# A change to a kernel

A Trainium2 kernel in raw Bass. Each change is traced through the code before it is run; then its result is given, and at the end why.

## The inputs

From the reference program:

~~~python
kernel_name = 'mk_xattn_seq_d4_seqx_r4_0dc8f4'
~~~

The reference program's inputs, by name, type and shape:

~~~text
x: float32 [2, 1024, 256]
ctx_768: float32 [2, 64, 192]
mask_BxS_bf0: bool [2, 1024]
mask_BxS2_bf0: bool [2, 64]
mask_BxS2_if1: int32 [2, 64]
L0_xattn_ln1_w: float32 [256]
L0_xattn_ln1_b: float32 [256]
L0_xattn_qkv_w: float32 [256, 768]
L0_xattn_qkv_b: float32 [768]
L0_xattn_proj_w: float32 [256, 256]
L0_xattn_proj_b: float32 [256]
L0_xattn_ln2_w: float32 [256]
L0_xattn_ln2_b: float32 [256]
L0_xattn_q_w: float32 [256, 256]
L0_xattn_q_b: float32 [256]
L0_xattn_k_w: float32 [192, 256]
L0_xattn_k_b: float32 [256]
L0_xattn_v_w: float32 [192, 256]
L0_xattn_v_b: float32 [256]
L0_xattn_out_w: float32 [256, 256]
L0_xattn_out_b: float32 [256]
L0_xattn_ln3_w: float32 [256]
L0_xattn_ln3_b: float32 [256]
L0_xattn_mlp1_w: float32 [256, 1024]
L0_xattn_mlp1_b: float32 [1024]
L0_xattn_mlp2_w: float32 [1024, 256]
L0_xattn_mlp2_b: float32 [256]
L1_xattn_W_proj: float32 [192, 256]
L1_xattn_b_proj: float32 [256]
L1_xattn_g_state: float32 [256]
L1_xattn_beta_state: float32 [256]
L1_xattn_g_input: float32 [256]
L1_xattn_beta_input: float32 [256]
L1_xattn_g_out: float32 [256]
L1_xattn_beta_out: float32 [256]
L1_xattn_W_u: float32 [512, 256]
L1_xattn_b_u: float32 [256]
L1_xattn_W_r: float32 [512, 256]
L1_xattn_b_r: float32 [256]
L1_xattn_W_n: float32 [512, 256]
L1_xattn_b_n: float32 [256]
L2_xattn_ln1_g: float32 [256]
L2_xattn_ln1_b: float32 [256]
L2_xattn_ln2_g: float32 [256]
L2_xattn_ln2_b: float32 [256]
L2_xattn_ln3_g: float32 [256]
L2_xattn_ln3_b: float32 [256]
L2_xattn_sa_wq: float32 [256, 1024]
L2_xattn_sa_wk: float32 [256, 1024]
L2_xattn_sa_wv: float32 [256, 1024]
L2_xattn_sa_wo: float32 [1024, 256]
L2_xattn_sa_bo: float32 [256]
L2_xattn_ca_wq: float32 [256, 1024]
L2_xattn_ca_wk: float32 [192, 1024]
L2_xattn_ca_wv: float32 [192, 1024]
L2_xattn_ca_wo: float32 [1024, 256]
L2_xattn_ca_bo: float32 [256]
L2_xattn_ff_w1: float32 [256, 2048]
L2_xattn_ff_b1: float32 [2048]
L2_xattn_ff_w2: float32 [1024, 256]
L2_xattn_ff_b2: float32 [256]
L3_xattn_Wq: float32 [256, 2048]
L3_xattn_Wk: float32 [192, 2048]
L3_xattn_Wv: float32 [192, 2048]
L3_xattn_Wo: float32 [2048, 256]
L3_xattn_gamma: float32 [256]
L3_xattn_beta: float32 [256]
~~~

## The kernel

This version passes the check below. Parts that the changes do not touch are left out, as marked.

~~~python
import numpy as np
import concourse.bass as bass
from concourse import mybir
from contextlib import ExitStack
ALU = mybir.AluOpType
ACT = mybir.ActivationFunctionType
AX = mybir.AxisListType
F32 = mybir.dt.float32
F32R = mybir.dt.float32r
BF16 = mybir.dt.bfloat16
ds = bass.ds
P = 128
B, T, C = 2, 1024, 256
# ... lines 14 to 16 left out
TB = T // P
EPS = 1e-5
MASKED = -1e30
class Steps:
    def __init__(self, sem, names):
        self.sem, self.names, self.next = sem, names, 0
        assert len(set(names)) == len(names)
    def value(self, name, turn=0):
        return turn * len(self.names) + (self.names.index(name) + 1)
# ... lines 26 to 44 left out
def part_attention0(nc, e, A, small):
    with ExitStack() as ctx:
        sb = lambda n, s, d=F32: ctx.enter_context(nc.sbuf_tensor(n, s, d))
        sem = lambda n: ctx.enter_context(nc.semaphore(n))
        G, STACKS, KEPT, RING, PARTS = 8, 3, 4, 3, 4
# ... lines 50 to 66 left out
        parts = [sb(f"qk_parts{i}", [P, 3, 512], BF16) for i in range(PARTS)]
# ... lines 68 to 73 left out
        top_parts = [sb(f"top_parts{i}", [32, 3, P], BF16) for i in range(2)]
# ... lines 75 to 89 left out
        s1_made, s1_free, top_split, top_out, top_in = (
            sem(n) for n in ("s1_made", "s1_free", "top_split", "top_out", "top_in"))
        s2_made, exp_made, pv_made, raw_made, turned, inverted, sa_made = (
            sem(n) for n in ("s2_made", "exp_made", "pv_made", "raw_made", "turned", "inverted", "sa_made"))
# ... lines 94 to 97 left out
        value_of = [VALUES.index((half, kt)) for half, kt, _ in UNITS]
# ... lines 99 to 103 left out
        FRONT = front_units()
# ... lines 105 to 113 left out
        def _(sp):
            def load(n):
                q, k, done = qs[n % STACKS], ks[n % STACKS], stack_in[n % STACKS]
                if n >= STACKS:
                    sp.wait_ge(s2_made, N2 * (n - STACKS + 1))
# ... lines 119 to 122 left out
                for i, (of_q, of_k) in enumerate(PRODUCTS):
                    for stack, w, part in ((q, 0, of_q), (k, 1, of_k)):
                        sp.dma_start(stack[16 * i:16 * i + 16], e.qk_dram[w, n, part].rearrange(
                            "(j d) t -> d j t", j=4)).then_inc(done, 16)
                sp.dma_start(k[99:100], e.mask_dram[n // 4:n // 4 + 1]).then_inc(done, 16)
            def tops(n):
                sp.wait_ge(top_split, 4 * (n + 1))
                sp.dma_start(e.top_dram[n % 2].rearrange("s r q -> r s q"), top_parts[n % 2][:]).then_inc(top_out, 16)
                sp.wait_ge(top_out, 16 * (n + 1))
                sp.dma_start(qs[n % STACKS][96:99], e.top_dram[n % 2].rearrange("s (j t) q -> s j (t q)", j=4)
                             ).then_inc(top_in, 16)
            def store(f):
                w, fc, cols = weights_of(FRONT[f])
                u, b = qk_of[f], FRONT[f][3] // 2
                sp.wait_ge(low_made, u + 1)
                for half in range(2):
                    sp.dma_start(e.qk_dram[w, 4 * b + 2 * fc + half, :, :, cols.start - b * T:cols.stop - b * T].rearrange(
                        "s f t -> f s t"), parts[u % PARTS][64 * half:64 * half + 64, :, :]).then_inc(stored[u % PARTS], 16)
# ... lines 141 to 191 left out
        def _(pool):
            def clear(n):
                pool.wait_ge(s2_made, N2 * (n - STACKS + 1))
                pool.memset(qs[n % STACKS][96:99], 0.0).then_inc(rows_cleared, 1)
            def split(n):
                f, rest, parts = top[n % 2], top_rest[n % 2], top_parts[n % 2]
                pool.wait_ge(s1_free, N1 * (n + 1))
                if n >= 2:
                    pool.wait_ge(top_out, 16 * (n - 1))
                pool.tensor_copy(parts[:, 0, :], f).then_inc(top_split, 1)
                pool.wait_ge(top_split, 4 * n + 1)
                pool.tensor_tensor(out=rest, in0=f, in1=parts[:, 0, :], op=ALU.subtract).then_inc(top_split, 1)
                pool.wait_ge(top_split, 4 * n + 2)
                pool.tensor_copy(parts[:, 1, :], rest).then_inc(top_split, 1)
                pool.wait_ge(top_split, 4 * n + 3)
                pool.tensor_tensor(out=parts[:, 2, :], in0=rest, in1=parts[:, 1, :],
                                   op=ALU.subtract).then_inc(top_split, 1)
            def low(f):
                u = qk_of[f]
                pool.wait_ge(mid_made, u + 1)
                pool.tensor_tensor(out=parts[u % PARTS][:, 2, :], in0=rest[u % PARTS], in1=parts[u % PARTS][:, 1, :],
# ... lines 213 to 236 left out
            split(0)
            for n in range(1, G):
                split(n)
# ... lines 240 to 251 left out
        def _(te):
            def tops(i):
# ... lines 254 to 261 left out
                if step == N1 - 1:
                    te.wait_ge(s1_free, i)
# ... lines 264 to 266 left out
                if i >= 2:
                    te.wait_ge(s1_free, i - 1)
# ... lines 269 to 280 left out
            def unit(u):
# ... lines 282 to 296 left out
                ins.then_inc(s2_made, 1)
# ... lines 298 to 307 left out
            def turn(n, half):
                te.wait_ge(raw_made, 2 * n + half + 1)
                for i in range(4):
                    ins = te.transpose(o[:, i * P:(i + 1) * P], raw[:, i * P:(i + 1) * P], e.ident[:])
                ins.then_inc(turned, 1)
            def front(f):
# ... lines 314 to 324 left out
                elif unit[0] == "Q":
                    w, fc, cols = weights_of(unit)
                    te.wait_ge(front_kept, FRONT.index(("T", 2 * unit[3] + 1)) + 1)
                    for k in range(KC):
                        ins = te.matmul(dst[:], qkv_w[:, k, w * C + fc * P:w * C + (fc + 1) * P], hT[:, k, cols],
# ... lines 330 to 383 left out
            for u in range(ALL):
# ... lines 385 to 388 left out
                for n, half in turns_after(u, TURN):
                    turn(n, half)
# ... lines 391 to 393 left out
        def _(dve):
            def tops(i):
# ... lines 396 to 398 left out
                if step == N1 - 1:
                    if n >= 2:
                        dve.wait_ge(top_split, 4 * (n - 1))
                    dve.tensor_scalar(top[n % 2], src[0:32, 0:P], -1.0, None, ALU.mult).then_inc(s1_free, 1)
# ... lines 403 to 405 left out
                if len(heads) == 1:
                    dve.tensor_reduce(row_max[:, heads[0], t:t + 1], src[:, 0:(t + 1) * P], AX.X,
                                      ALU.max).then_inc(s1_free, 1)
                else:
                    rows = src[:, 0:len(heads) * pitch].rearrange("p (j k) -> p j k", k=pitch)[:, :, 0:(t + 1) * P]
                    dve.tensor_reduce(row_max[:, heads[0]:heads[-1] + 1, t], rows, AX.X, ALU.max).then_inc(s1_free, 1)
# ... lines 412 to 438 left out
            def rest_of(f):
                w, fc, cols = weights_of(FRONT[f])
# ... lines 441 to 444 left out
                dve.scalar_tensor_tensor(out=rest[u % PARTS], in0=banks[f % 4][:],
                                         scalar=qkv_b[:, 2 * w + fc:2 * w + fc + 1], in1=parts[u % PARTS][:, 0, :],
# ... lines 447 to 480 left out
        def _(act):
            def keep(f):
# ... lines 483 to 488 left out
                elif unit[0] == "Q":
                    w, fc, cols = weights_of(unit)
# ... lines 491 to 494 left out
                    ins = act.activation(parts[u % PARTS][:, 0, :], src[:], ACT.Identity,
# ... lines 496 to 503 left out
            def mid(f):
                u = qk_of[f]
                act.wait_ge(rest_made, u + 1)
                act.activation(parts[u % PARTS][:, 1, :], rest[u % PARTS], ACT.Identity).then_inc(mid_made, 1)
# ... lines 508 to 551 left out
            for u in range(ALL):
                if u < G * N2:
# ... lines 554 to 557 left out
                    act.wait_ge(s2_made, u + 1)
                    if at >= KEPT:
                        act.wait_ge(pv_made, at - KEPT + 1)
                    elif u == 0:
# ... lines 562 to 568 left out
def part_project0(nc, e, A):
    with ExitStack() as ctx:
        sb = lambda n, s, d=F32: ctx.enter_context(nc.sbuf_tensor(n, s, d))
        sem = lambda n: ctx.enter_context(nc.semaphore(n))
# ... lines 573 to 576 left out
        turned, kept, made, added = (sem(f"prj_{n}") for n in ("turned", "kept", "made", "added"))
# ... lines 578 to 581 left out
        def _(sp):
            for done, loads in zip(e.chain_in, e.large):
                for dst, src in loads:
                    sp.dma_start(dst, src).then_inc(done, 16)
# ... lines 586 to 595 left out
        def _(te):
            def turn(u):
                if u >= 2:
                    te.wait_ge(kept, u - 1)
                for c in range(KC):
                    for i in range(2):
                        ins = te.transpose(tp[u % 2][:, (2 * c + i) * P:(2 * c + i + 1) * P],
                                           e.sa[:, 2 * u + i, c * P:(c + 1) * P], e.ident[:])
                ins.then_inc(turned, 1)
            turn(0)
            for u in range(N):
                if u + 1 < N:
                    turn(u + 1)
                te.wait_ge(kept, u + 1)
# ... lines 610 to 617 left out
        def _(act):
            for u in range(N):
# ... lines 620 to 625 left out
                ins.then_inc(kept, 1)
# ... lines 627 to 648 left out
    def __init__(self, nc, ctx, label, te, dve, act, pool, bias_columns, xc=None):
        self.nc = nc
        sem = lambda n: ctx.enter_context(nc.semaphore(n))
        self.te, self.dve, self.act, self.pool = (
            [Steps(sem(f"{label}_{name}{s}"), [n for n in order if s == (name == "vector") or
                                               not n.endswith(".turned_kept")]) for s in range(B)]
            for name, order in (("tensor", te), ("vector", dve), ("scalar", act), ("gpsimd", pool)))
# ... lines 656 to 670 left out
        sem = lambda n: ctx.enter_context(nc.semaphore(n))
# ... lines 672 to 683 left out
def after(engine, steps, name, turn):
    engine.wait_ge(steps.sem, steps.value(name, turn))
def after_spare(dve, ch, s, name, turn, steps=None):
    after(dve, (steps or ch.dve)[s], name, turn)
# ... lines 688 to 691 left out
def norm_vector(dve, ch, name, i, source, before=None, scaled=False, streams=range(B)):
# ... lines 693 to 719 left out
def scaled_vector(dve, ch, name, i, source, gain, bias, dst, done):
# ... lines 721 to 727 left out
    for s in range(B):
# ... lines 729 to 732 left out
        ins.then_inc(ch.dve[s].sem, ch.dve[s].one(done))
# ... lines 734 to 755 left out
def add_bias(te, ch, dst, c0, stop=True):
# ... lines 757 to 763 left out
def turn_step(te, ch, e, i, name, s, bank=0):
# ... lines 765 to 772 left out
def scores_tensor(te, ch, e, name, i, lhs, lhs_ready, m, cols, bias, turn, rows_later=None):
    for s in range(B):
        if s == 0:
            turn(0)
        after(te, ch.act[s], lhs_ready, i)
        for t in range(2):
            for c0 in range(0, cols, 512):
                dst = ch.ps[s][:, t * cols + c0:t * cols + c0 + 512]
# ... lines 781 to 783 left out
                if bias is not None and rows_later is None:
                    ins = add_bias(te, ch, dst, bias + s * cols + c0)
            if rows_later is None:
                ins.then_inc(ch.te[s].sem, ch.te[s].one(f"{name}.scores{t}"))
            if s == 0 and t == 0:
                turn(1)
    if rows_later is not None:
        te.wait_ge(ch.rows_made, rows_later)
        for s in range(B):
            for t in range(2):
                for c0 in range(0, cols, 512):
                    ins = add_bias(te, ch, ch.ps[s][:, t * cols + c0:t * cols + c0 + 512], bias + s * cols + c0)
                ins.then_inc(ch.te[s].sem, ch.te[s].one(f"{name}.scores{t}"))
def cross_tensor(te, ch, e, name, i, vw, cols, out_bias):
    def turn(s):
        for t in range(2):
            after(te, ch.pool[s], f"{name}.probs{t}", i)
            for c in range(cols // P):
                ins = te.transpose(ch.ps[s][:, c * 256 + t * P:c * 256 + (t + 1) * P],
                                   scores_of(ch, s, cols)[:, t, c * P:(c + 1) * P], e.ident[:])
        ins.then_inc(ch.te[s].sem, ch.te[s].one(f"{name}.turned"))
    turn(0)
    for s in range(B):
        after(te, (ch.act, ch.dve)[s][s], f"{name}.turned_kept", i)
        for t in range(2):
            dst = ch.ps[s][:, t * C:(t + 1) * C]
            for c in range(cols // P):
                ins = te.matmul(dst, ch.pT[s][:, c, t * P:(t + 1) * P], vw[:, s, c, :],
                                start=c == 0, stop=c == cols // P - 1 and out_bias is None)
# ... lines 813 to 816 left out
            elif s == 0:
                turn(1)
def scores_of(ch, s, cols):
    return ch.scores[s][:].rearrange("p t n -> p (t n)")[:, 0:2 * cols].rearrange("p (t n) -> p t n", t=2)
# ... lines 821 to 823 left out
def cross_vector(dve, ch, name, i, cols):
    heads = cols // S2
    by_head = lambda ap: ap.rearrange("p (h k) -> p h k", k=S2)
    sc = lambda s, t: by_head(scores_of(ch, s, cols)[:, t])
# ... lines 828 to 835 left out
    for s in range(B):
        for t in range(2):
            src, top = by_head(ch.ps[s][:, t * cols:(t + 1) * cols]), ch.top[s][:, t, 0:heads]
# ... lines 839 to 848 left out
    dve.tensor_copy(ch.pT[1][:, 0:cols // P, :].rearrange("p c n -> p (c n)"), ch.ps[1][:, 0:2 * cols]).then_inc(
# ... lines 850 to 852 left out
def cross_scalar(act, ch, name, i, cols):
    for s in range(B):
        for t in range(2):
            after(act, ch.dve[s], f"{name}.less{t}", i)
            sc = scores_of(ch, s, cols)[:, t]
            act.activation(sc, sc, ACT.Exp).then_inc(ch.act[s].sem, ch.act[s].one(f"{name}.exp{t}"))
    after(act, ch.te[0], f"{name}.turned", i)
    for half in (slice(0, cols // 256), slice(cols // 256, cols // P)):
# ... lines 861 to 863 left out
def cross_gpsimd(pool, ch, name, i, cols):
    heads = cols // S2
    for s in range(B):
        for t in range(2):
            after(pool, ch.dve[s], f"{name}.inverse{t}", i)
            sc = scores_of(ch, s, cols)[:, t].rearrange("p (h k) -> p h k", k=S2)
# ... lines 870 to 876 left out
def chain_loads0(nc, e, A, sb):
# ... lines 878 to 884 left out
    cols = {"ln2_g": "L0_xattn_ln2_w", "ln2_b": "L0_xattn_ln2_b", "ln3_g": "L0_xattn_ln3_w", "ln3_b": "L0_xattn_ln3_b",
# ... lines 886 to 889 left out
    for n, src in cols.items():
# ... lines 891 to 898 left out
def part_chain0(nc, e, A):
    with ExitStack() as ctx:
# ... lines 901 to 906 left out
        act_steps = ["n2.hT", "ca.qT", *cross_scalar_steps("ca"), "ca.vT", "n3.hT", "mlp.gelu",
                     "x.T", "n4.hT", "rt.exp", "rt.kept", "n5.hT",
# ... lines 909 to 926 left out
        sem = lambda n: ctx.enter_context(nc.semaphore(n))
# ... lines 928 to 933 left out
        n7_stats_made, n7_moments_made, n7_shifted, n7_rstd_made, n7_h_made, n7_turned, n7_kept = (
            sem(f"n7_{n}") for n in ("stats_made", "moments_made", "shifted", "rstd_made", "h_made", "turned", "kept"))
# ... lines 936 to 942 left out
        def _(te):
# ... lines 944 to 966 left out
            def cross(i, first):
                def turn(s):
                    for t in range(2):
                        after(te, ch.pool[s], f"ca.probs{t}", i)
                        for c in range(8):
                            ins = te.transpose(ch.ps[s][:, c * 256 + t * P:c * 256 + (t + 1) * P],
                                               ch.scores[s][:, t, c * P:(c + 1) * P], e.ident[:])
                    ins.then_inc(ch.te[s].sem, ch.te[s].one("ca.turned"))
# ... lines 975 to 988 left out
                turn(0)
                values(0)
                turn(1)
# ... lines 992 to 996 left out
            def emit(i, first, last):
# ... lines 998 to 1023 left out
                def routed(s):
                    after(te, ch.act[s], "rt.kept", i)
# ... lines 1026 to 1060 left out
                for s in range(B):
                    after(te, ch.act[s], "mlp.gelu", i)
                    for t in range(2):
# ... lines 1064 to 1069 left out
                        elif s == 1:
# ... lines 1071 to 1177 left out
        def _(act):
# ... lines 1179 to 1189 left out
            def emit(i, first, last):
# ... lines 1191 to 1216 left out
                def routing_kept(s):
                    after(act, ch.te[s], "rt.turned", i)
                    act.activation(rpT[s][:], ch.ps[s][0:S2, 1024:1024 + 256], ACT.Identity).then_inc(
                        *one(s, "rt.kept"))
# ... lines 1221 to 1298 left out
def part_attention2(nc, e, A):
    with ExitStack() as ctx:
        sb = lambda n, s, d=F32: ctx.enter_context(nc.sbuf_tensor(n, s, d))
        sem = lambda n: ctx.enter_context(nc.semaphore(n))
        two = range(2)
        PAIRS, U, KEPT, SLOTS, CHUNKS, RING, GROUP = 16, 16, 5, 5, 4, 3, 4
        S1 = 32
        w = [e.sa_w0, e.sa_w1] + [[sb(f"sa_w{n}{i}", [P, KC, 256]) for n in "qkv"] for i in range(2, CHUNKS)]
        wo_w, wo_brep = e.wide, sb("wo_brep", [P, C])
        aT = sb("aT2", [P, SLOTS, T])
        qf, kf = [sb(f"q_full{i}", [P, T]) for i in two], [sb(f"k_full{i}", [P, T]) for i in two]
        qr, kr = sb("q_round", [P, T], F32R), sb("k_round", [P, T], F32R)
        v = [sb(f"v_pair{i}", [P, TB, P]) for i in two]
        probs = [sb(f"pr{i}", [P, 2, 512]) for i in range(KEPT)]
        total = [sb(f"total{h}", [P, 2, 512]) for h in two]
        rden, raw = e.spare, [e.vcol[:].rearrange("p b c d -> p (b c d)"), e.o_w[:].rearrange("p k c -> p (k c)")]
        vec, LATE, TURNS_LATE = e.w0.vec, 2, 4
        last_x = lambda s: e.x[:, TILES - 4 + 2 * s:TILES - 2 + 2 * s, :]
        late_h = aT[:, 3:5, :].rearrange("p a (t c) -> p (a t) c", c=C)
        late_bank = lambda q: ring[q % 2]
        n6_stats, n6_moments, n6_rstd = sb("n6_stats", [P, 4, 6]), sb("n6_moments", [P, 4, 2]), sb("n6_rstd", [P, 4])
        n7_stats, n7_moments, n7_rstd = sb("l7_stats", [P, TB, 6]), sb("l7_moments", [P, TB, 2]), sb("l7_rstd", [P, TB])
        power = sb("l7_power", [P, TB])
        part_max, row_max = sb("pmax", [P, 2, TB, 2]), sb("rmax", [P, 2, TB])
        top, top_rest = sb("top2", [16, P]), sb("top2_rest", [16, P])
        top_parts = [sb(f"top2_parts{i}", [16, 3, P], BF16) for i in two]
        shift = [sb(f"shift{i}", [P, T], BF16) for i in two]
        picks = sb("picks", [P, P], BF16)
        ring = [ctx.enter_context(nc.psum_tensor(f"ring2_{i}", [P, 512], F32)) for i in range(RING)]
        s2 = [ctx.enter_context(nc.psum_tensor(f"sc{i}", [P, 2, 512], F32)) for i in two]
        o = ctx.enter_context(nc.psum_tensor("o2", [P, 512], F32))
        w_in, wo_in = [e.sa_w0_in] + [sem(f"sa_w_in{i}") for i in range(1, CHUNKS)], sem("wo_in")
        rows_set, shift_set = sem("rows_set2"), sem("shift_set")
# ... lines 1332 to 1338 stand in the diff
        cand_less, cand_gated, mixed, power_set = (sem(n) for n in ("cand_less", "cand_gated", "mixed_late", "power_set2"))
        n6_stats_made, n6_moments_made, n6_shifted, n6_rstd_made, n6_h_made, finished = (
            sem(f"n6_{n}") for n in ("stats_made", "moments_made", "shifted", "rstd_made", "h_made", "finished"))
        n7_stats_made, n7_moments_made, n7_shifted, n7_rstd_made, late_h_made, late_turned, late_kept = (
            sem(f"l7_{n}") for n in ("stats_made", "moments_made", "shifted", "rstd_made", "h_made", "turned", "kept"))
        head = (slice(0, 64), slice(64, P))
        halves = (slice(0, 512), slice(512, T))
        DEN_AT = 1
        LAG = 2
        turns = []
        for n in range(PAIRS + 1):
            for u in range(U if n < PAIRS else DEN_AT + 1):
                turns += [("unit", n, u)] if n < PAIRS else []
                turns += [("sum", n, 0)] if u == 8 + DEN_AT else [("sum", n - 1, 1)] if u == DEN_AT and n else []
        turn_at = {step: i for i, step in enumerate(turns)}
        order_of = lambda n, u: turn_at["unit", n, u]
        den_order = lambda n, h: turn_at["sum", n, h]
        block = ctx.enter_context(nc.Block())
        BEHIND_SCORES = {3: 3, 4: 2, 5: 2, 6: 2, 7: 2, 8: 2, 9: 2, 10: 2, 11: 3}
        BEHIND_VALUES = {3: 3, 5: 3, 7: 3, 9: 3}
        TURNED_AT, VALUES_AT = 12, (13, 15)
        first_max = lambda u, values: (sum(c for at, c in BEHIND_SCORES.items() if at < u + values)
                                       + sum(c for at, c in BEHIND_VALUES.items() if at < u))
        behind_scores = lambda u: range(first_max(u, False), first_max(u, False) + BEHIND_SCORES.get(u, 0))
        behind_values = lambda u: range(first_max(u, True), first_max(u, True) + BEHIND_VALUES.get(u, 0))
# ... lines 1364 to 1369 stand in the diff
            return [(n // GROUP - 1, t) for t in (range(2) if u == 13 else range(2, TB))]
        @block.sync
        def _(sp):
            for i in range(1, CHUNKS):
                for tile, src in attention2_loads(A, w[i], i):
                    sp.dma_start(tile, src).then_inc(w_in[i], 16)
# ... lines 1376 to 1395 stand in the diff
                b, p, dst, half = n // 8, n % 8, ring[bank_of_step[i]], i % 2
                if i == 0 and p % 2 == 0 and n < 8:
                    te.wait_ge(w_in[p // 2], 48)
                if i == 0 and n == LATE + 2:
                    te.wait_ge(late_kept, TURNS_LATE)
# ... lines 1401 to 1407 stand in the diff
                    te.wait_ge(kept, 6 * n + 1)
                elif i >= 4:
                    te.wait_ge(s1_free, S1 * n + S1 - 5 + i)
                cols = slice(p % 2 * P, (p % 2 + 1) * P)
                tokens_of = lambda c0, c1: e.hT[:, :, b * T + c0:b * T + c1]
                if i < 4:
                    for k in range(KC):
                        ins = te.matmul(dst[:], w[p // 2][i // 2][:, k, cols],
                                        tokens_of(512 * half, 512 * half + 512)[:, k], start=k == 0, stop=k == KC - 1)
                else:
                    for t in range(4):
                        for k in range(KC):
                            c0 = 512 * half + t * P
                            ins = te.matmul(dst[:, t * P:(t + 1) * P], tokens_of(c0, c0 + P)[:, k],
                                            w[p // 2][2][:, k, cols], start=k == 0, stop=k == KC - 1)
                ins.then_inc(proj_made, 1)
# ... lines 1424 to 1443 stand in the diff
                    te.wait_ge(late_kept, q - 1)
                for c in range(KC):
                    for t in range(2):
                        ins = te.transpose(late_bank(q)[:, (2 * c + t) * P:(2 * c + t + 1) * P],
                                           late_h[:, 2 * q + t, c * P:(c + 1) * P], e.ident[:])
                ins.then_inc(late_turned, 1)
            def project_out(group, t):
                if t == 0:
                    te.wait_ge(a_made, 2 * GROUP * (group + 1))
# ... lines 1453 to 1459 stand in the diff
                    te.wait_ge(wo_added, TB * group + t)
                for i in range(GROUP):
                    n = GROUP * group + i
                    ins = te.matmul(ring[t % 2][:, 0:C], aT[:, n % SLOTS, t * P:(t + 1) * P], wo_w[:, n % 8, :],
                                    start=i == 0, stop=i == GROUP - 1)
                ins.then_inc(wo_made, 1)
# ... lines 1466 to 1472 stand in the diff
                keys = slice(kt * P, (kt + 1) * P)
                for j in two:
                    te.matmul(s2[at % 2][:, j], picks[head[j]], shift[n % 2][head[j], halves[half]], start=True,
                              stop=False)
                for j in two:
                    ins = te.matmul(s2[at % 2][:, j], kf[n % 2][head[j], keys], qf[n % 2][head[j], halves[half]],
                                    start=False, stop=True)
                ins.then_inc(s2_made, 1)
            def den(n, h):
                at = den_order(n, h)
                te.wait_ge(s2_free, at - 1)
                te.wait_ge(sums, 7 * (2 * n + h + 1))
                for j in two:
                    ins = te.matmul(s2[at % 2][64 * j:64 * j + 64, 0], e.ones[:], total[h][:, j], start=True, stop=True)
                ins.then_inc(s2_made, 1)
            def values(n, u):
                half, kt = divmod(u, 8)
                te.wait_ge(s2_free, order_of(n, u) + 1)
                if kt == 0 and (n or half):
                    te.wait_ge(raw_made, 2 * n + half)
                for j in two:
# ... lines 1494 to 1504 stand in the diff
            te.wait_ge(shift_set, 2)
            for n in range(PAIRS):
                more = n + 1 < PAIRS
                for u in range(0, U, 2):
                    for x in (u, u + 1):
                        unit(n, x)
                        if more:
# ... lines 1512 to 1518 stand in the diff
                    if u == 8:
                        den(n, 0)
                    if u == 0 and n:
                        den(n - 1, 1)
                    if more:
                        for i in behind_values(u + 1):
                            maxima(n + 1, i)
                        if u == 0:
                            for i in range(4):
                                project(n + 1, i)
                        if u + 1 in VALUES_AT:
                            project(n + 1, 4 + VALUES_AT.index(u + 1))
                    if n == LATE and u + 1 in VALUES_AT:
                        for q in (range(1) if u + 1 == VALUES_AT[0] else range(1, TURNS_LATE)):
                            turn_late(q)
                    for group, t in outs(n, u + 1):
                        project_out(group, t)
            for g in range(U * PAIRS - LAG, U * PAIRS):
                values(*divmod(g, U))
            den(PAIRS - 1, 1)
            for t in range(TB):
                project_out(PAIRS // GROUP - 1, t)
        @block.gpsimd
        def _(pool):
            for h in two:
                pool.memset(shift[h][:], 0.0).then_inc(shift_set, 1)
            pool.memset(power[:], -0.5).then_inc(power_set, 1)
            pool.wait_ge(power_set, 1)
            for s in two:
                pool.tensor_tensor(out=e.cand0[s][:], in0=e.cand0[s][:], in1=e.xc0[s][:], op=ALU.subtract
                                   ).then_inc(cand_less, 1)
            for s in two:
# ... lines 1551 to 1553 left out
            for s in two:
                pool.wait_ge(cand_gated, s + 1)
                pool.tensor_tensor(out=e.xc0[s][:], in0=e.xc0[s][:], in1=e.cand0[s][:], op=ALU.add).then_inc(mixed, 1)
            def rstd_of(count, moments, rstd, moments_made, shifted, made):
                pool.wait_ge(moments_made, 1)
                pool.tensor_tensor(out=rstd[:], in0=moments[:, :, 1], in1=e.eps[:].to_broadcast([P, count]),
                                   op=ALU.add).then_inc(shifted, 1)
                pool.wait_ge(shifted, 1)
                pool.tensor_tensor(out=rstd[:], in0=rstd[:], in1=power[:, 0:count], op=ALU.pow).then_inc(made, 1)
            for n in range(PAIRS):
                for u in range(U):
                    half, kt = divmod(u, 8)
                    if n == 0 and u == 15:
                        rstd_of(4, n6_moments, n6_rstd, n6_moments_made, n6_shifted, n6_rstd_made)
                    if n == 1 and u == 15:
                        rstd_of(TB, n7_moments, n7_rstd, n7_moments_made, n7_shifted, n7_rstd_made)
                    if kt == 0:
                        continue
                    at, count = U * n + u, 7 * (2 * n + half) + kt - 1
                    pool.wait_ge(s2_free, order_of(n, u) + 1)
                    if kt == 1:
                        if n:
                            pool.wait_ge(s2_made, den_order(n - 1, half) + 1)
                        other = probs[(at - 1) % KEPT]
                    else:
                        pool.wait_ge(sums, count)
                        other = total[half]
                    pool.tensor_tensor(out=total[half][:], in0=other[:], in1=probs[at % KEPT][:],
# ... lines 1582 to 1594 stand in the diff
                                ).then_inc(rounded, 1)
            def maxima(n, i):
                t, half, j = i // 4, i // 2 % 2, i % 2
# ... lines 1598 to 1622 stand in the diff
                dve.wait_ge(rden_made, 2 * n + h + 1)
                dve.wait_ge(raw_made, 2 * n + h + 1)
                if n == 3 and h == 0:
                    dve.wait_ge(late_turned, TURNS_LATE)
                if n >= SLOTS and h == 0:
                    dve.wait_ge(wo_made, TB * ((n - SLOTS) // GROUP + 1))
                dve.tensor_tensor(out=aT[:, n % SLOTS, halves[h]], in0=raw[h], in1=rden[h],
                                  op=ALU.mult).then_inc(a_made, 1)
            def add_out(group, t):
                dve.wait_ge(wo_made, TB * group + t + 1)
                if group:
                    dve.wait_ge(wo_added, TB * (group - 1) + t + 2)
                x = e.x[:, group // 2 * TB + t, :]
                dve.tensor_tensor(out=x, in0=ring[t % 2][:, 0:C], in1=x, op=ALU.add).then_inc(wo_added, 1)
            def bias_out():
                dve.wait_ge(wo_in, 32)
                dve.wait_ge(late_h_made, 1)
                dve.tensor_tensor(out=e.x[:], in0=e.x[:], in1=wo_brep[:].unsqueeze(1).to_broadcast([P, TILES, C]),
                                  op=ALU.add).then_inc(wo_added, 1)
                dve.wait_ge(wo_added, 1)
            def moments_of(tiles, first, stats, moments, stats_made, moments_made):
                for t in range(tiles):
                    ins = dve.bn_stats(stats[:, t, :], first(t))
                ins.then_inc(stats_made, 1)
                dve.wait_ge(stats_made, 1)
# ... lines 1648 to 1650 left out
            def finish_chain():
                dve.wait_ge(n6_rstd_made, 1)
                for s in two:
                    for t in two:
                        ins = dve.scalar_tensor_tensor(
                            out=last_x(s)[:, t, :], in0=e.xc0[s][:, t, :], scalar=n6_moments[:, 2 * s + t, 0:1],
                            in1=vec["o_g"][:], op0=ALU.subtract, op1=ALU.mult)
                    ins.then_inc(n6_h_made, 1)
                for s in two:
                    dve.wait_ge(n6_h_made, s + 1)
                    for t in two:
                        ins = dve.scalar_tensor_tensor(
                            out=last_x(s)[:, t, :], in0=last_x(s)[:, t, :], scalar=n6_rstd[:, 2 * s + t:2 * s + t + 1],
                            in1=vec["o_b"][:], op0=ALU.mult, op1=ALU.add)
                    ins.then_inc(finished, 1)
            def late(n, u):
                if (n, u) == (0, 13):
                    dve.wait_ge(mixed, 2)
                    moments_of(4, lambda t: e.xc0[t // 2][:, t % 2, :], n6_stats, n6_moments, n6_stats_made,
                               n6_moments_made)
                elif (n, u) == (0, 15):
                    finish_chain()
                elif (n, u) == (1, 13):
                    dve.wait_ge(finished, 2)
                    moments_of(TB, lambda t: e.x[:, TB + t, :], n7_stats, n7_moments, n7_stats_made, n7_moments_made)
                elif (n, u) == (1, 15):
                    dve.wait_ge(n7_rstd_made, 1)
                    for t in range(TB):
                        ins = dve.tensor_scalar(late_h[:, t, :], e.x[:, TB + t, :], n7_moments[:, t, 0:1],
                                                n7_rstd[:, t:t + 1], ALU.subtract, ALU.mult)
# ... lines 1681 to 1692 stand in the diff
                        divide(n - 1, 1)
                    if n + 1 < PAIRS:
                        if u == DEN_AT:
                            for i in range(4):
                                rounding(n + 1, i)
# ... lines 1698 to 1708 stand in the diff
            divide(PAIRS - 1, 1)
            for t in range(TB):
                add_out(PAIRS // GROUP - 1, t)
# ... lines 1712 to 1718 stand in the diff
                        act.wait_ge(s2_made, order_of(n - 2, U - 1) + 1)
                    act.activation((qf, kf)[i // 2][n % 2][:, halves[half]], ring[bank_of_step[i]][:], ACT.Identity,
                                   scale=0.125 if i < 2 else 1.0).then_inc(kept, 1)
                else:
                    if n >= 2 and half == 0:
                        act.wait_ge(pv_made, U * (n - 1))
                    act.activation(v[n % 2][:, 4 * half:4 * half + 4, :].rearrange("p t f -> p (t f)"), ring[bank_of_step[i]][:],
                                   ACT.Identity).then_inc(kept, 1)
            def keep_late(q):
                act.wait_ge(late_turned, q + 1)
                for c in range(KC):
                    ins = act.activation(e.hT[:, c, T + q * 256:T + (q + 1) * 256], late_bank(q)[:, c * 256:(c + 1) * 256],
                                         ACT.Identity, bias=vec["l2_b"][:, c:c + 1], scale=vec["l2_g"][:, c:c + 1])
                ins.then_inc(late_kept, 1)
            def copy_out(n, h):
                act.wait_ge(pv_made, U * n + 8 * h + 8)
                if n:
                    act.wait_ge(a_made, 2 * (n - 1) + h + 1)
                act.activation(raw[h], o[:], ACT.Identity).then_inc(raw_made, 1)
            def invert(n, h):
                at = den_order(n, h)
                act.wait_ge(s2_made, at + 1)
                if n:
                    act.wait_ge(a_made, 2 * (n - 1) + h + 1)
# ... lines 1743 to 1749 stand in the diff
                    at, here = order_of(n, u), U * n + u
                    act.wait_ge(s2_made, at + 1)
                    if here >= KEPT:
                        act.wait_ge(pv_made, here - KEPT + 1)
                        half, kt = divmod((here - KEPT) % U, 8)
                        if kt:
                            act.wait_ge(sums, 7 * (2 * ((here - KEPT) // U) + half) + kt)
                        else:
                            act.wait_ge(sums, 7 * (2 * ((here - KEPT) // U) + half) + 1)
                    act.activation(probs[here % KEPT][:], s2[at % 2][:], ACT.Exp).then_inc(s2_free, 1)
                    if u == 8 + DEN_AT:
                        copy_out(n, 0)
                        invert(n, 0)
                    if u == DEN_AT and n:
                        copy_out(n - 1, 1)
                        invert(n - 1, 1)
                    if n + 1 < PAIRS:
                        if u == DEN_AT:
                            for i in range(4):
                                keep(n + 1, i)
                        if u in VALUES_AT:
                            keep(n + 1, 4 + VALUES_AT.index(u))
                    if n == LATE and u in VALUES_AT:
                        for q in (range(1) if u == VALUES_AT[0] else range(1, TURNS_LATE)):
# ... lines 1774 to 1782 left out
def part_context2(nc, e, A, later):
    with ExitStack() as ctx:
        sb = lambda n, s, d=F32: ctx.enter_context(nc.sbuf_tensor(n, s, d))
        sem = lambda n: ctx.enter_context(nc.semaphore(n))
# ... lines 1787 to 1808 left out
        bank = lambda n: ps[names.index(n) % 8]
# ... lines 1810 to 1886 left out
        def _(te):
            def made(name, ins):
                ins.then_inc(pe.sem, pe.one(name))
            def free(name):
                if names.index(name) >= 8:
                    te.wait_ge(ev.sem, names.index(name) - 7)
# ... lines 1893 to 2143 left out
def program(nc, A, out):
    with ExitStack() as ctx:
# ... lines 2146 to 2186 left out
        sem = lambda n: ctx.enter_context(nc.semaphore(n))
# ... lines 2188 to 2192 left out
        e.top_dram = nc.dram_tensor("top_dram", [2, 3, 32, P], BF16).ap()
# ... lines 2194 to 2219 left out
~~~

## The check

Each version is built for the chip and then run in the instruction-level simulator with its race detector on. The run must end, and the outputs must be finite and agree with the reference within bounds. A version can fail by a data race, a semaphore race, a deadlock, NaN or inf, wrong values, a read of memory that it has not written, or a refusal by the build. The simulator fills memory that was never written with NaN and refuses most reads of bytes that still belong to an earlier tile.

## Change 1, to the kernel above

~~~diff
--- before.py
+++ after.py
@@ -1332,7 +1332,7 @@
         proj_made, kept, rounded = sem("proj_made"), sem("proj_kept"), sem("proj_rounded")
         s1_made, s1_free, max_made, max_turned, top_made = (
             sem(n) for n in ("s1m", "s1f", "max_made2", "max_turned2", "top_made2"))
-        top_out, shift_in = sem("top_out2"), sem("shift_in")
+        top_out, shift_in, first_shift_in = sem("top_out2"), sem("shift_in"), sem("first_shift_in")
         s2_made, s2_free, pv_made, sums = sem("s2m"), sem("s2f"), sem("pvm"), sem("sums")
         raw_made, rden_made, a_made, wo_made, wo_added = sem("rawm"), sem("rdenm"), sem("am"), sem("wo_made"), sem("wo_added")
         logs = sem("logm")
@@ -1364,6 +1364,8 @@
         assert sum(BEHIND_SCORES.values()) + sum(BEHIND_VALUES.values()) == S1
         bank_of_step = (0, 1, 2, 0, 1, 2)
         bank_of_max = lambda i: (i + 1) % RING
+        FIRST_STEPS = (0, 2, 3, 1, 4, 5)
+        count_of = lambda n, i: 6 * n + (i if n else FIRST_STEPS.index(i)) + 1
         def outs(n, u):
             if n == 0 or n % GROUP or u not in (13, 15):
                 return ()
@@ -1376,20 +1378,26 @@
             sp.dma_start(wo_w, A["L2_xattn_sa_wo"].rearrange("(k p) c -> p k c", p=P)).then_inc(wo_in, 16)
             sp.dma_start(wo_brep[:], A["L2_xattn_sa_bo"].partition_broadcast(P)).then_inc(wo_in, 16)
             sp.wait_ge(shift_set, 2)
+            def shift_out(m, n, cols, done):
+                t0, t1 = cols[0] // P, cols[1] // P
+                sp.wait_ge(top_made, 5 * (m + 1))
+                sp.dma_start(e.top_dram[m % 2, :, 0:16].rearrange("s r q -> r s q"), top_parts[m % 2][:]
+                             ).then_inc(top_out, 16)
+                sp.wait_ge(top_out, 16 * (m + 1))
+                if n >= 2:
+                    sp.wait_ge(s2_made, order_of(n - 2, U - 1) + 1)
+                for j in two:
+                    sp.dma_start(shift[n % 2][64 * j:64 * j + 3, cols[0]:cols[1]],
+                                 e.top_dram[m % 2, :, 8 * j + t0:8 * j + t1].rearrange("s t q -> s (t q)")
+                                 ).then_inc(done, 16)
             for n in range(PAIRS):
                 if n == LATE:
                     sp.wait_ge(finished, 2)
                     for i, (tile, src) in enumerate(context2_loads(A, e.ctx_w0, 0)):
                         sp.dma_start(tile, src).then_inc(e.ctx_w0_in[min(i, 1)], 16)
-                sp.wait_ge(top_made, 5 * (n + 1))
-                sp.dma_start(e.top_dram[n % 2, :, 0:16].rearrange("s r q -> r s q"), top_parts[n % 2][:]
-                             ).then_inc(top_out, 16)
-                sp.wait_ge(top_out, 16 * (n + 1))
-                if n >= 2:
-                    sp.wait_ge(s2_made, order_of(n - 2, U - 1) + 1)
-                for j in two:
-                    sp.dma_start(shift[n % 2][64 * j:64 * j + 3], e.top_dram[n % 2, :, 8 * j:8 * j + 8].rearrange(
-                        "s t q -> s (t q)")).then_inc(shift_in, 16)
+                if n == 0:
+                    shift_out(0, 0, (0, 512), first_shift_in)
+                shift_out(n + 1, n, (0, T) if n else (512, T), shift_in)
         @block.tensor
         def _(te):
             def project(n, i):
@@ -1401,7 +1409,9 @@
                 if i == 0 and n > GROUP and n % GROUP == 2:
                     te.wait_ge(wo_added, 1 + TB * (n // GROUP))
                 if i == 0 and n:
-                    te.wait_ge(top_made, 5 * (n - 1) + 1)
+                    te.wait_ge(top_made, 5 * n + 1)
+                elif n == 0 and i == 1:
+                    te.wait_ge(s1_free, S1 // 2)
                 elif i in (1, 2) and n:
                     te.wait_ge(kept, 6 * (n - 1) + 4 + i)
                 elif i == 3:
@@ -1424,20 +1434,22 @@
             def maxima(n, i):
                 t, half, j = i // 4, i // 2 % 2, i % 2
                 if i == 0:
-                    te.wait_ge(kept, 6 * n + 4)
-                    te.wait_ge(rounded, 4 * n + 4)
+                    te.wait_ge(rounded, 4 * n + (4 if n else 3))
+                elif n == 0 and i == S1 // 2:
+                    te.wait_ge(rounded, 4)
+                    te.wait_ge(top_made, 1)
                 elif i >= RING:
                     te.wait_ge(s1_free, S1 * n + i - RING + 1)
                 te.matmul(ring[bank_of_max(i)][:], qr[head[j], t * P:(t + 1) * P], kr[head[j], halves[half]], start=True,
                           stop=True).then_inc(s1_made, 1)
-            def turn(n):
-                te.wait_ge(max_made, n + 1)
+            def turn(m):
+                te.wait_ge(max_made, m + 1)
                 te.transpose(ring[0][0:16, 0:P], row_max[:].rearrange("p j t -> p (j t)"), e.ident[:]
                              ).then_inc(max_turned, 1)
             def turn_late(q):
                 te.wait_ge(late_h_made, 1)
                 if q == 0:
-                    te.wait_ge(top_made, 5 * (LATE + 1) + 1)
+                    te.wait_ge(top_made, 5 * (LATE + 2) + 1)
                 elif q == 1:
                     te.wait_ge(kept, 6 * (LATE + 1) + 5)
                 else:
@@ -1453,7 +1465,7 @@
                     if group == 0:
                         te.wait_ge(wo_in, 32)
                     if group < PAIRS // GROUP - 1:
-                        te.wait_ge(top_made, 5 * (GROUP * (group + 1) + 1) + 1)
+                        te.wait_ge(top_made, 5 * (GROUP * (group + 1) + 2) + 1)
                 else:
                     if t == 1 and group < PAIRS // GROUP - 1:
                         te.wait_ge(kept, 6 * (GROUP * (group + 1) + 1) + 5)
@@ -1466,7 +1478,9 @@
             def unit(n, u):
                 half, kt = divmod(u, 8)
                 at = order_of(n, u)
-                if u == 0:
+                if n == 0 and u == 0:
+                    te.wait_ge(first_shift_in, 32)
+                elif u == 0 or n == 0 and u == 8:
                     te.wait_ge(shift_in, 32 * (n + 1))
                 if at >= 2:
                     te.wait_ge(s2_free, at - 1)
@@ -1494,11 +1508,15 @@
                     ins = te.matmul(o[64 * j:64 * j + 64], v[n % 2][:, kt, 64 * j:64 * j + 64],
                                     probs[(U * n + u) % KEPT][:, j], start=kt == 0, stop=kt == TB - 1)
                 ins.then_inc(pv_made, 1)
-            for i in range(4):
+            for i in FIRST_STEPS[0:3]:
                 project(0, i)
-            for i in range(S1):
+            for i in range(S1 // 2):
                 maxima(0, i)
             turn(0)
+            project(0, 1)
+            for i in range(S1 // 2, S1):
+                maxima(0, i)
+            turn(1)
             for i in (4, 5):
                 project(0, i)
             te.wait_ge(rows_set, 2)
@@ -1512,7 +1530,7 @@
                             for i in behind_scores(x):
                                 maxima(n + 1, i)
                             if x == TURNED_AT:
-                                turn(n + 1)
+                                turn(n + 2)
                     for g in (U * n + u - LAG, U * n + u + 1 - LAG):
                         if g >= 0:
                             values(*divmod(g, U))
@@ -1582,13 +1600,14 @@
                                        op=ALU.add).then_inc(sums, 1)
         @block.vector
         def _(dve):
+            dve.memset(part_max[:], 0.0)
             dve.memset(picks[:], 0.0).then_inc(rows_set, 1)
             dve.wait_ge(rows_set, 1)
             for j in two:
                 ins = dve.memset(picks[64 * j:64 * j + 3], 1.0)
             ins.then_inc(rows_set, 1)
             def rounding(n, i):
-                dve.wait_ge(kept, 6 * n + i + 1)
+                dve.wait_ge(kept, count_of(n, i))
                 if n and i % 2 == 0:
                     dve.wait_ge(s1_made, S1 * n)
                 dve.tensor_copy((qr, kr)[i // 2][:, halves[i % 2]], (qf, kf)[i // 2][n % 2][:, halves[i % 2]]
@@ -1598,25 +1617,25 @@
                 dve.wait_ge(s1_made, S1 * n + i + 1)
                 dve.tensor_reduce(part_max[:, j, t, half:half + 1], ring[bank_of_max(i)][:], AX.X,
                                   ALU.max).then_inc(s1_free, 1)
-            def finish_maxima(n):
-                dve.wait_ge(s1_free, S1 * (n + 1))
-                if n:
-                    dve.wait_ge(max_turned, n)
+            def finish_maxima(m):
+                dve.wait_ge(s1_free, S1 * m if m else S1 // 2)
+                if m:
+                    dve.wait_ge(max_turned, m)
                 dve.tensor_tensor(out=row_max[:], in0=part_max[:, :, :, 0], in1=part_max[:, :, :, 1],
                                   op=ALU.max).then_inc(max_made, 1)
-            def split(n):
-                parts = top_parts[n % 2]
-                dve.wait_ge(max_turned, n + 1)
+            def split(m):
+                parts = top_parts[m % 2]
+                dve.wait_ge(max_turned, m + 1)
                 dve.tensor_scalar(top[:], ring[0][0:16, 0:P], -1.0, None, ALU.mult).then_inc(top_made, 1)
-                dve.wait_ge(top_made, 5 * n + 1)
-                if n >= 2:
-                    dve.wait_ge(top_out, 16 * (n - 1))
+                dve.wait_ge(top_made, 5 * m + 1)
+                if m >= 2:
+                    dve.wait_ge(top_out, 16 * (m - 1))
                 dve.tensor_copy(parts[:, 0, :], top[:]).then_inc(top_made, 1)
-                dve.wait_ge(top_made, 5 * n + 2)
+                dve.wait_ge(top_made, 5 * m + 2)
                 dve.tensor_tensor(out=top_rest[:], in0=top[:], in1=parts[:, 0, :], op=ALU.subtract).then_inc(top_made, 1)
-                dve.wait_ge(top_made, 5 * n + 3)
+                dve.wait_ge(top_made, 5 * m + 3)
                 dve.tensor_copy(parts[:, 1, :], top_rest[:]).then_inc(top_made, 1)
-                dve.wait_ge(top_made, 5 * n + 4)
+                dve.wait_ge(top_made, 5 * m + 4)
                 dve.tensor_tensor(out=parts[:, 2, :], in0=top_rest[:], in1=parts[:, 1, :],
                                   op=ALU.subtract).then_inc(top_made, 1)
             def divide(n, h):
@@ -1681,12 +1700,17 @@
                     ins.then_inc(late_h_made, 1)
                 elif (n, u) == (3, 13):
                     bias_out()
-            for i in range(4):
+            for i in FIRST_STEPS[0:3]:
                 rounding(0, i)
-            for i in range(S1):
+            for i in range(S1 // 2):
                 maxima(0, i)
             finish_maxima(0)
             split(0)
+            rounding(0, 1)
+            for i in range(S1 // 2, S1):
+                maxima(0, i)
+            finish_maxima(1)
+            split(1)
             for n in range(PAIRS):
                 for u in range(U):
                     if u == DEN_AT and n:
@@ -1698,11 +1722,11 @@
                         for i in (*behind_scores(u), *behind_values(u)):
                             maxima(n + 1, i)
                         if u == TURNED_AT - 1:
-                            finish_maxima(n + 1)
+                            finish_maxima(n + 2)
                     if u == TURNED_AT - 1:
                         divide(n, 0)
                     if u == TURNED_AT and n + 1 < PAIRS:
-                        split(n + 1)
+                        split(n + 2)
                     late(n, u)
                     for group, t in outs(n, u):
                         add_out(group, t)
@@ -1712,7 +1736,7 @@
         @block.scalar
         def _(act):
             def keep(n, i):
-                act.wait_ge(proj_made, 6 * n + i + 1)
+                act.wait_ge(proj_made, count_of(n, i))
                 half = i % 2
                 if i < 4:
                     if n >= 2 and half == 0:
@@ -1743,7 +1767,7 @@
                 act.activation(rden[h], s2[at % 2][:, 0], ACT.Ln).then_inc(s2_free, 1)
                 act.wait_ge(s2_free, at + 1)
                 act.activation(rden[h], rden[h], ACT.Exp, scale=-1.0).then_inc(rden_made, 1)
-            for i in range(6):
+            for i in FIRST_STEPS:
                 keep(0, i)
             for n in range(PAIRS):
                 for u in range(U):
~~~

### Trace

1. Hunks in order.
 - Names: new semaphore `first_shift_in`.
 - `FIRST_STEPS = (0, 2, 3, 1, 4, 5)` and `count_of`: indices for `proj_made` and `kept`.
 - SP: `shift_out(m, n, cols, done)`. It touches `top_parts`, `top_dram`, `shift`, `top_out`, `first_shift_in` and `shift_in`.
 - `project`: thresholds on `top_made`, and a new `s1_free` wait for step (0,1).
 - `maxima`, `turn`, `turn_late`, `project_out`: new waits on ring banks 0, 1 and 2, and thresholds raised by one round.
 - `unit`: the shift wait is split for pair 0.
 - PE prologue: two rounds of maxima. In the loop, `turn(n + 2)`.
 - DVE: memset of `part_max`, `rounding` by `count_of`, `finish_maxima(m)`, `split(m)`, a two-round prologue and loop calls with n + 2.
 - ACT: `keep` by `count_of`, in `FIRST_STEPS` order.

2. Projection order and counts for pair 0. PE issues steps 0, 2, 3, then 1, then 4, 5. ACT runs `for i in FIRST_STEPS: keep(0, i)`. `count_of(0, i)` gives 1, 4, 2, 3, 5, 6 for i = 0..5, so step 2 waits `proj_made` 2, step 3 waits 3 and step 1 waits 4. This matches the order in which PE increments. For n >= 1 it is 6n+i+1, as before. Steps 4 and 5 stay at positions 5 and 6, so `te.wait_ge(kept, 6 * (n - 1) + 4 + i)` still names them for n = 1.

3. Are the ring banks safe in the first round? `bank_of_step` puts steps 0, 2, 3 on banks 0, 2, 0. Step 3 takes `elif i == 3` and waits `kept` 1, which is step 0. `maxima(0, 0)` waits `rounded` 3. DVE produces it with roundings 0, 2, 3, each behind `kept` 1, 2, 3. `bank_of_max` for i = 0, 1, 2 is 1, 2, 0: bank 1 is untouched, bank 2 was kept at count 2 and bank 0 at count 3. From i = 3 on, `s1_free >= i - 2` frees the bank used three steps earlier. The removed `kept` wait is covered through DVE, for n >= 1 as well, since `rounded` 4n+4 follows `kept` 6n+4.

4. Do the first 16 maxima need data not yet made? With t = i//4, i = 0..15 gives t = 0..3, that is `qr` columns 0..511, and both key halves. That is Q half 0 (step 0) and K halves 0 and 1 (steps 2 and 3). All three are rounded, so the query rows of the first half get complete maxima over every key.

5. The seam between rounds.
 - `turn(0)` writes bank 0. Its last maximum there is i = 14, and `max_made` 1 follows `s1_free` 16.
 - `project(0, 1)` writes bank 1, last used by i = 15. It waits `s1_free` 16.
 - `maxima(0, 16)` uses bank 2, last used by i = 13, already free. It waits `rounded` 4 and `top_made` 1.
 - i = 17 uses bank 0, which `split(0)` has read once `top_made` is 1.
 - i = 18 uses bank 1, which ACT has read before `rounded` 4 (`kept` 4).

 The seam closes for every bank.

6. End of the second round. Maxima 29, 30, 31 sit on banks 0, 1, 2. `turn(1)` waits `max_made` 2, behind `s1_free` 32. Step 4 (bank 1) waits `s1_free` 31 and step 5 (bank 2) waits 32. `project(1, 0)` on bank 0 waits `top_made` 6, the first increment of `split(1)`.

7. Could the prologue deadlock?
 - DVE after 16 reductions runs `finish_maxima(0)`, then `split(0)`, which waits `max_turned` 1.
 - PE's `turn(0)` needs only `max_made` 1. PE then needs `s1_free` 16, already reached.
 - ACT keeps step 1 at `proj_made` 4, DVE rounds at `kept` 4, and PE goes on.
 - `split(0)` and `split(1)` skip the `top_out` wait, so SP is not on that path.

 No cycle.

8. `part_max` in `finish_maxima(0)`: t = 4..7 were not reduced yet. Who wrote them? `dve.memset(part_max[:], 0.0)` did. It has no increment of its own. The `picks` memset behind it increments `rows_set`, and DVE waits for that value. The Trainium skill states that the VectorE queue is strict FIFO and that a semaphore wait is needed for same-engine reads. The wait on the later memset covers the earlier one, as it does for loops whose last `ins` alone increments. PE still sees `rows_set` reach 2. The zero rows become `top` rows that shift round 0 never reads.

9. `row_max`, `top` and `top_parts` reuse. `finish_maxima(1)` waits `max_turned` 1 before overwriting `row_max`. Its reads of `part_max` are preceded by `s1_free` 32. The reductions of the second round follow `split(0)`'s wait on `max_turned`, hence follow the first read of `part_max`. `split(1)` writes `top` after the `top_made` waits of `split(0)`, and its later write of `top_rest` comes after its wait on 5m+2 = 7. At m = 2, `split` waits `top_out` 16, so the DMA from `top_parts[0]` has landed.

10. SP, first trips.
 - `shift_out(0, 0, (0, 512), first_shift_in)`: `top_made` 5, `top_out` 16, then two [3, 512] copies from rows 8j..8j+3, giving `first_shift_in` 32.
 - `shift_out(1, 0, (512, T), shift_in)`: `top_made` 10, `top_out` 32, rows 8j+4..8j+7, giving `shift_in` 32.
 - n = 1: m = 2, `top_made` 15, `shift_in` 64.
 - Last, n = 15: m = 16 needs `top_made` 85. DVE makes splits 0, 1 and n+2 for n = 0..14, which is 17 splits and 85 increments.

 The row layout "p (j t)" gives row 8j+t, so the slices match. Source and destination shapes agree.

11. Does the second shift DMA race with the first units? Units (0, 0..7) read `shift[0][head[j], halves[0]]`, columns 0..511. The DMA writes 512..1023. Unit (0, 8) waits `shift_in` 32. The condition parses as `u == 0 or (n == 0 and u == 8)`, and x reaches 8. Both shift buffers are memset before SP's `shift_set` 2.

12. Is `top_dram` overwritten while a shift DMA reads it? SP does not wait on the shift DMA itself. m = 2 writes `top_dram[0]` after `top_made` 15, which needs `turn(2)`, issued after unit (0, 12). PE had by then waited `first_shift_in` 32 and `shift_in` 32, so readers m = 0 and m = 1 are both done. m = 3 follows `turn(3)` in pair 1, later still. m = 4 follows `turn(4)` in pair 2, after `shift_in` 64. The DMA page's warning about unordered DMAs is met by these completion waits.

13. Can increments of a later round meet a `shift_in` wait? Round n+1's DMAs need `split(n + 2)`, so `turn(n + 2)` after unit (n, 12), beyond PE's wait for 32(n+1). For n = 0 that wait is at u = 8, still before 12. Had round 0 shared one semaphore between halves the count would blur, but it has its own.

14. Loop thresholds. `turn(n+2)` waits `max_made` n+3; `finish_maxima(n+2)` waits `s1_free` 32(n+2), all maxima of pair n+1 (512 at n = 14). `project(n, 0)` in trip n-1 waits 5n+1, and the latest split is m = n. `turn_late(0)` at n = 2 waits 21, the first step of `split(4)`. `project_out` at n = 4 waits 31, `split(6)`. At these points the split sits at u = 12 on DVE, before the consumer at 13.

15. `kf` and `qf` for unit (0, 0): PE has passed `rounded` 4, behind `kept` 4. `v` is kept on ACT before the exponentials that `values` waits on. The total number of semaphores cannot be formed from the printed lines; growth is one.

16. Nothing found breaks. The riskiest new access is the overwrite of `top_dram[0]` by m = 2 while only `first_shift_in` tracks its reader. `te.wait_ge(first_shift_in, 32)` ahead of `turn(n + 2)` closes it. The forecast is a pass.

Verdict before the run: it passes the check (chance of passing: 88 in 100).

### Result

The version passed the check.

## Why change 1 passed

A near version failed with a semaphore race:

~~~text
SemaphoreRace: SP (I-7459) increments semaphore 196:shift_in from 32 to 48 and is not ordered after PE (I-7656)'s wait for it >= 32, which can be met by SP (I-7454) (incremented it to 16), SP (I-7455) (incremented it to 32) and also by SP (I-7455) (incremented it to 32) and this update: on hardware the wait may pass after either.
~~~

From that version to this one:

~~~diff
--- before.py
+++ after.py
@@ -1333,5 +1333,5 @@
         s1_made, s1_free, max_made, max_turned, top_made = (
             sem(n) for n in ("s1m", "s1f", "max_made2", "max_turned2", "top_made2"))
-        top_out, shift_in = sem("top_out2"), sem("shift_in")
+        top_out, shift_in, first_shift_in = sem("top_out2"), sem("shift_in"), sem("first_shift_in")
         s2_made, s2_free, pv_made, sums = sem("s2m"), sem("s2f"), sem("pvm"), sem("sums")
         raw_made, rden_made, a_made, wo_made, wo_added = sem("rawm"), sem("rdenm"), sem("am"), sem("wo_made"), sem("wo_added")
@@ -1379,5 +1379,5 @@
             sp.dma_start(wo_brep[:], A["L2_xattn_sa_bo"].partition_broadcast(P)).then_inc(wo_in, 16)
             sp.wait_ge(shift_set, 2)
-            def shift_out(m, n, cols):
+            def shift_out(m, n, cols, done):
                 t0, t1 = cols[0] // P, cols[1] // P
                 sp.wait_ge(top_made, 5 * (m + 1))
@@ -1390,5 +1390,5 @@
                     sp.dma_start(shift[n % 2][64 * j:64 * j + 3, cols[0]:cols[1]],
                                  e.top_dram[m % 2, :, 8 * j + t0:8 * j + t1].rearrange("s t q -> s (t q)")
-                                 ).then_inc(shift_in, 16)
+                                 ).then_inc(done, 16)
             for n in range(PAIRS):
                 if n == LATE:
@@ -1397,6 +1397,6 @@
                         sp.dma_start(tile, src).then_inc(e.ctx_w0_in[min(i, 1)], 16)
                 if n == 0:
-                    shift_out(0, 0, (0, 512))
-                shift_out(n + 1, n, (0, T) if n else (512, T))
+                    shift_out(0, 0, (0, 512), first_shift_in)
+                shift_out(n + 1, n, (0, T) if n else (512, T), shift_in)
         @block.tensor
         def _(te):
@@ -1479,6 +1479,8 @@
                 half, kt = divmod(u, 8)
                 at = order_of(n, u)
-                if u == 0 or n == 0 and u == 8:
-                    te.wait_ge(shift_in, 32 * (n + 2 if u or n else 1))
+                if n == 0 and u == 0:
+                    te.wait_ge(first_shift_in, 32)
+                elif u == 0 or n == 0 and u == 8:
+                    te.wait_ge(shift_in, 32 * (n + 1))
                 if at >= 2:
                     te.wait_ge(s2_free, at - 1)
~~~

The riskiest place is pair 0, where two rounds of shift DMAs can be released before PE reaches its first unit. `turn(1)` sits in the PE prologue, so `split(1)` can bring `top_made` to 10 and SP can issue `shift_out(1, 0, ...)` while PE has not yet waited in unit (0, 0).

In the near version both rounds incremented `shift_in`. PE's `te.wait_ge(shift_in, 32 * (n + 2 if u or n else 1))` asked for 32 at unit (0, 0), and nothing ordered the second round's 32-to-48 increment after that wait or after the first round's increments that it counted. That is the race in the message; PE I-7656 is likely this wait and SP I-7459 the first DMA of round m = 1. The DMA page describes the same hazard: with two DMAs in flight on one semaphore, the later one's engine completions can fill the count.

Here `shift_out(0, 0, (0, 512), first_shift_in)` counts alone to 32 and nothing increments that semaphore again. `shift_in` gets 32 from m = 1. Its next increments, from m = 2, need `top_made` 15 and hence `turn(2)`, which PE issues after unit (0, 12), past its wait for 32 at u = 8. Later rounds repeat that order. The deciding rule is that a later increment that could satisfy a wait must be ordered after that wait or after the increments that the wait counted; the message names the missing order after the wait.

On a chip. No chip run of this version is shown, and a pass in the simulator leaves that open.

The trace in hindsight. Step 13 decided it: m = n + 2 needs `turn(n + 2)`, issued after unit (n, 12), so no next-round increment of `shift_in` is unordered with the wait for 32(n+1). It also said a semaphore shared between the halves would blur the count, and the near version's run shows that. Step 16 ranked the `top_dram[0]` overwrite as riskiest; the near version failed at the semaphore instead, though the line quoted, `te.wait_ge(first_shift_in, 32)`, is among the lines that differ. The pass settles for the simulator the doubts on ring banks, on the zeroed `part_max` and on the 17 splits. Step 15 could not form the semaphore total; the build accepted it. No verdict rested on left-out lines.

To carry over. When a change splits one DMA round into two that can both be in flight before the consumer's first wait, check whether the second round's increments are ordered after that wait or after the first round's increments; if they are ordered after neither and that wait is to count the first round alone, the rounds need such an order or a semaphore each.
